# A change to a kernel

A Trainium2 kernel in Tile. Each change is traced through the code before it is run; then its result is given, and at the end why.

## The inputs

From the reference program:

~~~python
kernel_name = 'mk_conv_preact_d2_conv_nchw8_5b6c1f'
def setup_inputs(seed: int = 0):
    np.random.seed(seed)
    _w = jnp.asarray
    def _rec_inputs():
        import jax
        import jax.numpy as jnp
        _gk = jax.random.key(seed)
        x = 0.4999 + 0.2886 * jax.random.normal(jax.random.fold_in(_gk, 1), (32, 8, 256, 256), jnp.float32)
        return x
    x = _rec_inputs()
    def _L0_conv_setup():
        import jax, jax.numpy as jnp
        import numpy as np
        B, C_IN, C_OUT, HID, H, W = (32, 8, 8, 128, 256, 256)
        R, EPS, BETA, STEPS = (3.9, 0.3, 0.15, 15)
        GATE_HID = 8
        def _conv(x, w, b=None, groups=1):
            kh, kw = (w.shape[-2], w.shape[-1])
            y = jax.lax.conv_general_dilated(x, w, window_strides=(1, 1), padding=[(kh // 2, kh // 2), (kw // 2, kw // 2)], dimension_numbers=('NCHW', 'OIHW', 'NCHW'), feature_group_count=groups)
            if b is not None:
                y = y + b[None, :, None, None]
            return y
        key = jax.random.key(seed)
        ks = jax.random.split(key, 10)
        x = jax.random.uniform(ks[0], (B, C_IN, H, W), dtype=jnp.float32)
        K_raw = jnp.abs(jax.random.uniform(ks[1], (C_OUT, 1, 3, 3), dtype=jnp.float32))
        K_local = K_raw / K_raw.sum(axis=(-1, -2), keepdims=True)
        s = 0.05
        Wp = jax.random.normal(ks[2], (HID, C_IN, 3, 3), dtype=jnp.float32) * s
        bp = jax.random.normal(ks[3], (HID,), dtype=jnp.float32) * s
        Wu = jax.random.normal(ks[4], (C_OUT, HID, 1, 1), dtype=jnp.float32) * s
        bu = jax.random.normal(ks[5], (C_OUT,), dtype=jnp.float32) * s
        gate_in = C_IN + 2 * C_OUT
        Wg1 = jax.random.normal(ks[6], (GATE_HID, gate_in, 3, 3), dtype=jnp.float32) * s
        bg1 = jax.random.normal(ks[7], (GATE_HID,), dtype=jnp.float32) * s
        Wg2 = jax.random.normal(ks[8], (C_OUT, GATE_HID, 1, 1), dtype=jnp.float32) * s
        bg2 = jax.random.normal(ks[9], (C_OUT,), dtype=jnp.float32) * s
        return dict(x=x, K_local=K_local, Wp=Wp, bp=bp, Wu=Wu, bu=bu, Wg1=Wg1, bg1=bg1, Wg2=Wg2, bg2=bg2)
    _L0_conv_all = _L0_conv_setup()
    _L0_conv_in = {k: v for k, v in _L0_conv_all.items() if k in ('K_local', 'Wp', 'bp', 'Wu', 'bu', 'Wg1', 'bg1', 'Wg2', 'bg2', )}
    del _L0_conv_all
    def _L1_conv_setup():
        import jax
        import jax.numpy as jnp
        from jax import lax
        import numpy as np
        MAX_Q = 127.0
        def _quantize(v, scale):
            return jnp.clip(jnp.round(v * scale), -MAX_Q, MAX_Q)
        key = jax.random.key(seed)
        kx, kw, kb = jax.random.split(key, 3)
        x = jax.random.normal(kx, (32, 8, 384, 384), dtype=jnp.float32)
        weight = jax.random.normal(kw, (8, 8, 3, 3), dtype=jnp.float32) * 0.1
        bias = jax.random.normal(kb, (8,), dtype=jnp.float32) * 0.01
        return {'x': x, 'weight': weight, 'bias': bias}
    _L1_conv_all = _L1_conv_setup()
    _L1_conv_in = {k: v for k, v in _L1_conv_all.items() if k in ('weight', 'bias', )}
    del _L1_conv_all
    return {
        "x": x,
        "L0_conv_K_local": _L0_conv_in["K_local"],
        "L0_conv_Wp": _L0_conv_in["Wp"],
        "L0_conv_bp": _L0_conv_in["bp"],
        "L0_conv_Wu": _L0_conv_in["Wu"],
        "L0_conv_bu": _L0_conv_in["bu"],
        "L0_conv_Wg1": _L0_conv_in["Wg1"],
        "L0_conv_bg1": _L0_conv_in["bg1"],
        "L0_conv_Wg2": _L0_conv_in["Wg2"],
        "L0_conv_bg2": _L0_conv_in["bg2"],
        "L1_conv_weight": _L1_conv_in["weight"],
        "L1_conv_bias": _L1_conv_in["bias"],
    }
~~~

## The kernel

This version passes the check below.

~~~python
from contextlib import ExitStack
import numpy as np
import concourse.bass as bass
import concourse.tile as tile
from concourse import mybir
from concourse._compat import with_exitstack
F32 = mybir.dt.float32
BF16 = mybir.dt.bfloat16
F32R = mybir.dt.float32r
AF = mybir.ActivationFunctionType
ALU = mybir.AluOpType
AX = mybir.AxisListType
DRAM = bass.MemoryType.DRAM
PSUM = bass.MemoryType.PSUM
P = 128
C = 8
H = W = 256
HID = 128
R_CML, EPS_CML, BETA, STEPS = 3.9, 0.3, 0.15, 15
GN_EPS = 1e-5
MAX_Q = 127.0
ROUND = 1.5 * 2.0**23
NB = 19
STEP = 14
PW = W + 2
PROWS = 268
ROW = 2 * C * W
PART = PROWS * C * W
R4 = 32
NT = 9
TSTEP = 28
NJ = W // 4
GB = 4
NBUF = 3 * GB
FLOOR = -1.0e12
K_M, K_SEL, K_MASK, K_JUNK, K_GRP = 0, 384, 512, 514, 516
K_COLS = 520
NT8 = 8
def _constants():
    r, c = np.arange(P) // C, np.arange(P) % C
    k = np.zeros((P, K_COLS), np.float32)
    for dy in range(3):
        k[:, K_M + dy * P : K_M + (dy + 1) * P] = r[:, None] - r[None, :] == dy - 1
    same = (c[:, None] // 2) == (c[None, :] // 2)
    k[:, K_SEL : K_SEL + P] = same / 32.0
    k[:, K_MASK + 0] = r >= 1
    k[:, K_MASK + 1] = r <= 4
    q = np.arange(P) // R4
    k[:, K_JUNK + 0] = q >= 1
    k[:, K_JUNK + 1] = q == 0
    for g in range(4):
        k[:, K_GRP + g] = c // 2 == g
    return k
def _patches(kl):
    q, r = np.arange(P) // R4, 2 * (np.arange(P) % 16) + np.arange(P) // 16 % 2
    dq, ky = q[:, None] - q[None, :], r[:, None] - r[None, :] + 1
    upper = (q >= 2)[:, None] & np.ones((P, P), bool)
    kxs = [dq + 2, dq, np.where(upper, dq - 2, dq + 4)]
    out, centre = np.zeros((P, kl.shape[0], 3, P), np.float32), np.zeros((P, 3, P), np.float32)
    for i, kx in enumerate(kxs):
        ok = (kx >= 0) & (kx <= 2) & (ky >= 0) & (ky <= 2)
        for c in range(kl.shape[0]):
            out[:, c, i, :] = np.where(ok, kl[c][ky.clip(0, 2), kx.clip(0, 2)], 0.0)
        centre[:, i, :] = (kx == 1) & (ky == 1)
    return out, centre
@with_exitstack
def kernel_body(
    ctx: ExitStack,
    tc: tile.TileContext,
    x: bass.AP,
    konst: bass.AP,
    kloc: bass.AP,
    kcen: bass.AP,
    wp: bass.AP,
    wu: bass.AP,
    wg1: bass.AP,
    wg2: bass.AP,
    w1: bass.AP,
    bp: bass.AP,
    bvec: bass.AP,
    out: bass.AP,
):
    nc = tc.nc
    B = x.shape[0]
    V, S, G, T = nc.vector, nc.scalar, nc.gpsimd, nc.tensor
    def dram_ap(t, offset, dims):
        return bass.AP(t.tensor, t.offset + offset, dims)
    cp = ctx.enter_context(tc.tile_pool(name="const", bufs=1))
    dp = ctx.enter_context(tc.tile_pool(name="scratch", bufs=1, space=DRAM))
    masks = cp.tile([P, 2], F32, name="masks")
    sel = cp.tile([P, P], F32, name="sel")
    avg = cp.tile([P, P], F32, name="avg")
    mhalf = cp.tile([P, 4], F32, name="mhalf")
    lw = cp.tile([P, C, 3, P], F32, name="lw")
    junk = cp.tile([P, 2], F32, name="junk")
    grp = cp.tile([P, 4], F32, name="grp")
    mean_x = cp.tile([P, B, 4], F32, name="mean_x")
    rstd_x = cp.tile([P, B, 4], F32, name="rstd_x")
    gw = cp.tile([96, 2, 3, 32], F32, name="gw")
    gw2 = cp.tile([P, P], F32, name="gw2")
    qw = cp.tile([P, 3, P], BF16, name="qw")
    wp_hi = cp.tile([P, 3, HID], F32R, name="wp_hi")
    wp_lo = cp.tile([P, 3, HID], F32R, name="wp_lo")
    wu_z = cp.tile([HID, 56], F32, name="wu_z")
    bp_sb = cp.tile([P, 1], F32, name="bp_sb")
    bv = cp.tile([P, 4], F32, name="bv")
    sw = cp.tile([P, 1], F32, name="sw")
    mean_y = cp.tile([P, B], F32, name="mean_y")
    rstd_y = cp.tile([P, B], F32, name="rstd_y")
    dev_y = cp.tile([P, B], F32, name="dev_y")
    zt = cp.tile([P, 64], F32, name="zt")
    xp_s = [dp.tile([PROWS, 2, C, W], F32, name=f"xp_s{i}") for i in range(NBUF)]
    gs_s = [dp.tile([3, PROWS, C, W], F32, name=f"gs_s{i}") for i in range(NBUF)]
    y_s = [dp.tile([PROWS, C, W], F32, name=f"y_s{b}") for b in range(B)]
    with tc.tile_pool(name="prep", bufs=1) as pp, tc.tile_pool(name="prep2", bufs=2) as pp2:
        kt = pp.tile([P, K_COLS], F32, name="kt")
        nc.sync.dma_start(kt, konst)
        nc.sync.dma_start(lw, kloc)
        kc = pp.tile([P, 3, P], F32, name="kc")
        nc.sync.dma_start(kc, kcen)
        nc.sync.dma_start(gw, wg1)
        g2 = pp.tile([P, C], F32, name="g2")
        nc.sync.dma_start(g2, wg2)
        wl = pp.tile([P, 72], F32, name="wl")
        nc.sync.dma_start(wl, w1)
        wp32 = pp.tile([P, 3, HID], F32, name="wp32")
        nc.sync.dma_start(wp32, wp)
        V.tensor_copy(wp_hi, wp32)
        V.tensor_tensor(wp_lo, wp32, wp_hi.bitcast(F32), ALU.subtract)
        G.memset(wu_z, 0.0)
        nc.sync.dma_start(wu_z[:, 24:32], wu)
        nc.sync.dma_start(bp_sb, bp)
        nc.sync.dma_start(bv, bvec)
        G.memset(zt, 0.0)
        borders = []
        for t, at, n, w, rows in (
            *((t, 0, 2 * C, W, ((0, 1), (257, 1))) for t in xp_s),
            *((t, j * PART, C, W, ((0, 1), (257, 1))) for t in gs_s for j in range(3)),
            *((t, 0, C, W, ((0, 1), (257, 5), (262, 5), (267, 1))) for t in y_s),
        ):
            k = 64
            for row, m in rows:
                borders.append(
                    (
                        dram_ap(t, at + row * n * w, [[w, m * n], [k, w // k], [1, k]]),
                        zt[: m * n, :k].unsqueeze(1).to_broadcast([m * n, w // k, k]),
                    )
                )
        for _ in range(2 * NBUF):
            nc.scalar.dma_start(*borders.pop(0))
        V.tensor_copy(masks, kt[:, K_MASK : K_MASK + 2])
        V.tensor_copy(junk, kt[:, K_JUNK : K_JUNK + 2])
        V.tensor_copy(grp, kt[:, K_GRP : K_GRP + 4])
        V.tensor_copy(sel, kt[:, K_SEL : K_SEL + P])
        G.memset(avg, 1.0 / P)
        G.memset(mhalf, -0.5)
        lin = -R_CML * (1.0 - BETA)
        V.tensor_scalar(kc, kc, lin * (1.0 - EPS_CML), None, ALU.mult)
        for c in range(C):
            V.scalar_tensor_tensor(lw[:, c], lw[:, c], lin * EPS_CML, kc, ALU.mult, ALU.add)
        def blocks(dst, src, off):
            for dy in range(3):
                t = kt[:, K_M + dy * P : K_M + (dy + 1) * P].rearrange("p (r o) -> p r o", o=C)
                w = src[:, off(dy) : off(dy) + C].unsqueeze(1).to_broadcast([P, 16, C])
                if dy == 0:
                    V.tensor_tensor(dst.rearrange("p (r o) -> p r o", o=C), t, w, ALU.mult)
                else:
                    tmp = pp2.tile([P, P], F32, name="tmp", tag="tmp")
                    V.tensor_tensor(tmp.rearrange("p (r o) -> p r o", o=C), t, w, ALU.mult)
                    V.tensor_tensor(dst, dst, tmp, ALU.add)
        V.tensor_tensor(
            gw2.rearrange("p (r o) -> p r o", o=C),
            kt[:, K_M + P : K_M + 2 * P].rearrange("p (r o) -> p r o", o=C),
            g2.unsqueeze(1).to_broadcast([P, 16, C]),
            ALU.mult,
        )
        wmax = pp.tile([P, 1], F32, name="wmax")
        V.tensor_reduce(wmax, wl, AX.X, ALU.max, apply_absolute_value=True)
        wall = pp.tile([P, 1], F32, name="wall")
        G.partition_all_reduce(wall, wmax, P, bass.bass_isa.ReduceOp.max)
        V.reciprocal(sw, wall)
        V.tensor_scalar(sw, sw, MAX_Q, None, ALU.mult)
        V.tensor_scalar(wl, wl, sw, None, ALU.mult)
        V.tensor_scalar(wl, wl, ROUND, ROUND, ALU.add, ALU.subtract)
        V.tensor_scalar(wl, wl, MAX_Q, -MAX_Q, ALU.min, ALU.max)
        for dx in range(3):
            t32 = pp2.tile([P, P], F32, name="t32", tag="t32")
            blocks(t32, wl, lambda dy: (dy * 3 + dx) * C)
            V.tensor_copy(qw[:, dx, :], t32)
    with ExitStack() as one:
        one.enter_context(tc.manual_schedule(engines={mybir.EngineType.PE}))
        pool = lambda name, bufs, **kw: one.enter_context(
            tc.tile_pool(name=name, bufs=bufs, reuse_waits="tile", **kw)
        )
        hp, xp, sp2, gp, gip = pool("hp", 4), pool("xp", 2), pool("sp2", 1), pool("gp", 3), pool("gip", 2)
        st, wk, np_ = pool("st", 2), pool("wk", 2), pool("np", 1)
        ps_u, ps_a, ps_m = pool("ps_u", 3, space=PSUM), pool("ps_a", 1, space=PSUM), pool("ps_m", 1, space=PSUM)
        LOW, HIGH = slice(0, 64), slice(64, P)
        def unit():
            return ps_u.tile([P, 2, 512], F32, name="pt", tag="pt")
        def mark():
            one_ = ps_m.tile([P, 1], F32, name="mark", tag="mark")
            T.matmul(one_[HIGH], qw[HIGH, 0, HIGH], qw[HIGH, 0, 0:1], start=True, stop=True)
        fixed = lambda shape, name, dt=F32: np_.tile(shape, dt, name=name)
        hi, lo = fixed([P, 2, 2, W], "hi", F32R), fixed([P, 2, 2, W], "lo", F32R)
        ims = [fixed([P, 2, 8, PW], f"im{i}", F32R) for i in range(2)]
        for t in ims:
            for w in (0, PW - 1):
                G.memset(t[:, :, :, w].bitcast(F32), 0.0)
        TU = 2 * NT
        m_a = [fixed([P, TU, NJ + 2], f"m_a{i}") for i in range(2)]
        m_b = [fixed([P, TU, NJ + 1], f"m_b{i}") for i in range(2)]
        d_a = [fixed([P, TU, NJ], f"d_a{i}") for i in range(4)]
        d_b = [fixed([P, TU, NJ + 1], f"d_b{i}") for i in range(4)]
        for t in m_a:
            G.memset(t[:, :, 0], 0.0)
            G.memset(t[:, :, NJ + 1], 0.0)
        for t in d_b:
            G.memset(t[:, :, 0], 0.0)
            G.memset(t[:, :, NJ], 0.0)
        def normalise(jobs):
            def begin(b, gs):
                xrs = []
                for g in gs:
                    xr = xp.tile([P, 2, 2, W], F32, name="xr", tag="xr")
                    nc.sync.dma_start(
                        xr.rearrange("p c h w -> p (c h) w"),
                        dram_ap(x, (b * C + 2 * g) * H * W, [[W, P], [P * W, 4], [1, W]]),
                    )
                    xrs.append(xr)
                return b, gs, xrs
            def take(b, gs, xrs):
                mv = st.tile([P, 2, 2], F32, name="mv", tag="mv")
                stats = st.tile([P, 2, 2, 6], F32, name="stats", tag="stats")
                for i, xr in enumerate(xrs):
                    for j in range(2):
                        V.bn_stats(stats[:, i, j, :], xr[:, j].rearrange("p h w -> p (h w)"))
                    V.bn_aggr(mv[:, i, :], stats[:, i].rearrange("p j s -> p (j s)"))
                return b, gs, xrs, mv
            def scale(b, gs, xrs, mv):
                n = len(gs)
                m = mean_x[:, b, gs[0] : gs[0] + n]
                pm = unit()[:, 0, :]
                T.matmul(pm[:, 0:n], avg, mv[:, :n, 0], start=True, stop=True)
                V.tensor_copy(m, pm[:, 0:n])
                e = st.tile([P, 2], F32, name="e", tag="e")[:, :n]
                V.tensor_tensor(e, mv[:, :n, 0], m, ALU.subtract)
                V.tensor_tensor(e, e, e, ALU.mult)
                V.tensor_tensor(e, e, mv[:, :n, 1], ALU.add)
                return e
            def stores(b, g, xq):
                for h in range(2):
                    nc.sync.dma_start(
                        dram_ap(
                            gs_s[b % NBUF],
                            ((1 + P * h) * C + 2 * g) * W,
                            [[C * W, P], [W, 2], [1, W]],
                        ),
                        xq[:, :, h].rearrange("p c q j -> p c (q j)"),
                    )
                for h in range(2):
                    for j, src in enumerate((hi, lo)):
                        nc.sync.dma_start(
                            dram_ap(
                                xp_s[b % NBUF],
                                (1 + P * h) * ROW + (C * j + 2 * g) * W,
                                [[ROW, P], [W, 2], [1, W]],
                            ),
                            src.bitcast(F32)[:, :, h, :],
                        )
                ready.add((b, g))
            def end(b, gs, xrs, e):
                n = len(gs)
                pv = unit()[:, 0, :]
                T.matmul(pv[:, 0:n], avg, e, start=True, stop=True)
                rstd = rstd_x[:, b, gs[0] : gs[0] + n]
                V.tensor_scalar(rstd, pv[:, 0:n], GN_EPS, None, ALU.add)
                G.tensor_tensor(rstd, rstd, mhalf[:, 0:n], ALU.pow)
                for g, xr in zip(gs, xrs):
                    flat = xr.rearrange("p c h w -> p (c h w)")
                    V.tensor_scalar(
                        flat, flat, mean_x[:, b, g : g + 1], rstd_x[:, b, g : g + 1],
                        ALU.subtract, ALU.mult,
                    )
                    xq = sp2.tile([P, 2, 2, 4, NJ], F32, name="xq", tag="xq")
                    S.activation(
                        xq.rearrange("p c h q j -> p (c h) q j"),
                        xr.rearrange("p c h (j q) -> p (c h) q j", q=4),
                        AF.Copy,
                    )
                    V.tensor_copy(hi, xr)
                    G.tensor_tensor(lo, xr, hi.bitcast(F32), ALU.subtract)
                    yield 0.05
                    stores(b, g, xq)
                    yield 0.05
            ahead = None
            for job in [*jobs, None]:
                now = begin(*job) if job else None
                yield 0.05
                if ahead:
                    e = scale(*ahead)
                    yield 0.1
                    yield from end(*ahead[:3], e)
                ahead = take(*now) if job else None
                yield 0.05
        NG = B // GB
        ready = set()
        def lattice(g):
            def load(u):
                c, out, dmas = u % C, [], []
                assert all((u // C * GB + i, c // 2) in ready for i in range(GB))
                for s in range(2):
                    i = (2 * u + s) % 4
                    da, db = d_a[i], d_b[i]
                    for k in range(2):
                        src = gs_s[((u // C) * GB + 2 * s + k) % NBUF]
                        ts = slice(NT * k, NT * k + NT)
                        for i in range(8):
                            q, odd = divmod(i, 2)
                            dims = [[2 * C * W, 16], [TSTEP * C * W, NT], [1, NJ]]
                            dmas.append(
                                (
                                    da[16 * i : 16 * i + 16, ts, :],
                                    dram_ap(src, ((1 + odd) * C + c) * W + q * NJ, dims),
                                )
                            )
                    dmas.append((db[R4:, :, 0:NJ], da[: P - R4, :, :]))
                    dmas.append((db[:R4, :, 1 : 1 + NJ], da[P - R4 :, :, :]))
                    out.append((da, db))
                return out, dmas
            def begin(ds, s):
                da, db = ds[s]
                for ts in (slice(0, 10), slice(10, TU)):
                    if s == 0:
                        to, d = m_a[0][:, ts, 1 : 1 + NJ], da
                    else:
                        to, d = m_b[1][:, ts, :], db
                    V.scalar_tensor_tensor(to, d[:, ts, :], 1.0, d[:, ts, :], ALU.subtract, ALU.mult)
                    for t in (da, db):
                        S.activation(t[:, ts, :], t[:, ts, :], AF.Copy, scale=BETA)
            def store(b, c, fmt, t, k):
                dmas = []
                for q in range(4):
                    o = 1 if fmt == "b" and q == 0 else 0
                    phase = (q if fmt == "a" else (q + 3) % 4) * NJ
                    for odd in range(2):
                        part = R4 * q + 16 * odd
                        dst = dram_ap(
                            gs_s[b % NBUF],
                            PART + ((3 + odd) * C + c) * W + phase,
                            [[2 * C * W, 14], [TSTEP * C * W, NT], [1, NJ]],
                        )
                        dmas.append((dst, t[part + 1 : part + 15, NT * k : NT * k + NT, o : o + NJ]))
                qs = ((0, 4, 0, 0),) if fmt == "a" else ((0, 1, 3, 1), (1, 4, 0, 0))
                for i, row, tile_ in ((0, 0, 0), (15, H - 2, NT - 1)):
                    for q0, q1, phase, o in qs:
                        dst = dram_ap(
                            gs_s[b % NBUF],
                            PART + ((1 + row) * C + c) * W + phase * NJ,
                            [[NJ, q1 - q0], [C * W, 2], [1, NJ]],
                        )
                        dmas.append(
                            (dst, t[R4 * q0 + i : R4 * q1 : 16, NT * k + tile_, o : o + NJ])
                        )
                return dmas
            def background(n):
                for _ in range(min(n, len(later))):
                    nc.sync.dma_start(*later.pop(0))
                    n -= 1
                    issued[0] += 1
                if g == 0 and units.keys() - {0}:
                    for _ in range(min(n, len(borders))):
                        nc.sync.dma_start(*borders.pop(0))
            def exchange(t):
                t = t.rearrange("p (k t) j -> p k (t j)", k=2)
                n = (NT - 1) * (NJ + 2)
                above, below = slice(0, n), slice(NJ + 2, NJ + 2 + n)
                nc.sync.dma_start(t[0::16, :, below], t[14::16, :, above])
                nc.sync.dma_start(t[15::16, :, above], t[1::16, :, below])
            JOBS = ((0, 5), (5, 10), (10, 14), (14, 18))
            HALVES = ((slice(0, 10), 5), (slice(10, 18), 4))
            def half(c, step, s, d, m_a, m_b):
                a2b = (step + s) % 2 == 0
                n = NJ + 1 if a2b else NJ
                k = 0 if a2b else 1
                two = [unit(), unit()]
                def blocks(j, diagonal, first):
                    t0, t1 = JOBS[j]
                    pt = two[j // 2][:, j % 2, : (t1 - t0) * n].rearrange("p (t j) -> p t j", j=n)
                    own = m_a[:, t0:t1, 1 : 2 + NJ] if a2b else m_b[:, t0:t1, 0:NJ]
                    beside = m_a[:, t0:t1, 0 : 1 + NJ] if a2b else m_b[:, t0:t1, 1 : 1 + NJ]
                    if diagonal:
                        parts = ((LOW, LOW, k, own), (HIGH, HIGH, k, own))
                    elif a2b:
                        parts = ((LOW, HIGH, k, own), (HIGH, LOW, 2, beside))
                    else:
                        parts = ((HIGH, LOW, k, own), (LOW, HIGH, 2, beside))
                    for src, dst, w, rhs in parts:
                        T.matmul(pt[dst], lw[src, c, w, dst], rhs[src], start=first, stop=not first)
                for o, dg, first in ((1, 0, True), (3, 2, True), (0, 1, False), (2, 3, False)):
                    blocks(o, False, first)
                    blocks(dg, True, first)
                    if (o, dg) != (2, 3):
                        mark()
                gts = []
                for pt, (ts, w) in zip(two, HALVES):
                    gt = gp.tile([P, 10 * (NJ + 1)], F32, name="gt", tag="gt")[:, : 2 * w * n]
                    V.scalar_tensor_tensor(
                        gt.rearrange("p (u c) -> p u c", u=2), pt[:, :, : w * n], FLOOR,
                        d[:, ts, :].rearrange("p (u t) j -> p u (t j)", u=2), ALU.max, ALU.add,
                    )
                    gts.append(gt.rearrange("p (t j) -> p t j", j=n))
                for gt, (ts, w) in zip(gts, HALVES):
                    if step == STEPS - 1:
                        V.tensor_scalar(d[:, ts, :], gt, 0.0001, 1.0 - 0.0001, ALU.max, ALU.min)
                        continue
                    to = m_b[:, ts, :] if a2b else m_a[:, ts, 1 : 1 + NJ]
                    V.scalar_tensor_tensor(to, gt, 1.0, gt, ALU.subtract, ALU.mult)
                if step == STEPS - 1:
                    return a2b
                if a2b:
                    edge = m_b[:, :, 0 : NJ + 1 : NJ]
                    G.tensor_tensor(edge, edge, junk.unsqueeze(1).to_broadcast([P, TU, 2]), ALU.mult)
                else:
                    exchange(m_a)
                return a2b
            if g == 0:
                units[0], dmas = load(0)
                for d in dmas:
                    nc.sync.dma_start(*d)
                for s in range(2):
                    begin(units[0], s)
            for c in range(C):
                u = g * C + c
                for step in range(STEPS):
                    if step == 7 and u + 1 < NG * C:
                        units[u + 1], dmas = load(u + 1)
                        later.extend(dmas)
                    if step == STEPS - 1:
                        background(len(later))
                    for s in range(2):
                        d = units[u][s][1 if (step + s) % 2 == 0 else 0]
                        a2b = half(c, step, s, d, m_a[s], m_b[s])
                        if step == STEPS - 1:
                            for k in range(2):
                                later.extend(store(g * GB + 2 * s + k, c, "b" if a2b else "a", d, k))
                            if u + 1 in units:
                                begin(units[u + 1], s)
                        background(4)
                        yield 2.05
            stored[g] = issued[0] + len(later)
            if g == NG - 1:
                background(len(later))
        ORDER = ((0, 4, 1, 5), (2, 6, 3, 7))
        def rows(b, t):
            im = ims[(NT8 * b + t) % 2]
            for k in range(2):
                for q in range(2):
                    nc.sync.dma_start(
                        im.bitcast(F32)[64 * q : 64 * q + 48, k, :, 1 : 1 + W],
                        dram_ap(
                            xp_s[b % NBUF], (32 * t + 16 * k + 8 * q) * ROW, [[W, 48], [ROW, 8], [1, W]]
                        ),
                    )
            return im
        loaded = {}
        def nca(b):
            def hidden(pair):
                ph = unit()
                for dx in range(3):
                    for w in (wp_hi, wp_lo):
                        for i, rhs in enumerate(pair):
                            T.matmul(
                                ph[:, i, :].rearrange("p (h w) -> p h w", w=W),
                                w[64 * i : 64 * i + 48, dx, :],
                                rhs[:, :, dx : dx + W],
                                start=(dx == 0 and w is wp_hi),
                                stop=(dx == 2 and w is wp_lo),
                            )
                h = hp.tile([P, 2, 512], F32, name="h", tag="h")
                S.activation(h.rearrange("p i c -> p (i c)"), ph.rearrange("p i c -> p (i c)"), AF.Relu, bias=bp_sb)
                return h[:, 0, :], h[:, 1, :]
            pend = done = None
            def drain():
                acc, t, i, hs = pend
                for g in range(4):
                    T.matmul(
                        acc[32 * g : 32 * g + 32], wu_z[:, 24 - 8 * i : 56 - 8 * i], hs[4 * g + i],
                        start=(i == 0), stop=(i == 3),
                    )
                if i == 3:
                    o = wk.tile([P, 2, W], F32, name="nca", tag="nca", bufs=2)
                    S.activation(
                        o.rearrange("p k (q j) -> p k q j", q=4),
                        acc.rearrange("p (k j q) -> p k q j", k=2, q=4),
                        AF.Sigmoid, bias=bv[:, 2:3],
                    )
                    return (
                        dram_ap(
                            gs_s[b % NBUF],
                            2 * PART + (32 * t + 1) * C * W,
                            [[W, P], [16 * C * W, 2], [1, W]],
                        ),
                        o,
                    )
            ahead = loaded.pop(b, None) or rows(b, 0)
            for t in range(NT8):
                im = ahead
                acc = ps_a.tile([P, 512], F32, name="acc", tag="acc")
                for i in range(4):
                    hs = {}
                    for n in (i, i + 4):
                        hs[n], hs[n + 8] = hidden([im[64 * q : 64 * q + 48, :, n, :] for q in range(2)])
                        if n == 0:
                            if t < NT8 - 1:
                                ahead = rows(b, t + 1)
                            elif all((b + 1, g) in ready for g in range(4)):
                                loaded[b + 1] = rows(b + 1, 0)
                        yield 1.4
                    if i == 2 and done:
                        nc.sync.dma_start(*done)
                        done = None
                    if pend:
                        done = drain() or done
                    pend = (acc, t, i, hs)
                    yield 0.9
            done = drain()
            yield 0.9
            nc.sync.dma_start(*done)
        def scales(b):
            sc = st.tile([P, 3], F32, name="sc", tag="sc")
            pick = st.tile([P, 4], F32, name="pick", tag="pick")
            for i, t in enumerate((mean_x, rstd_x)):
                V.tensor_tensor(pick, t[:, b, :], grp, ALU.mult)
                V.tensor_reduce(sc[:, i : i + 1], pick, AX.X, ALU.add)
            V.reciprocal(sc[:, 2:3], sc[:, 1:2])
            return sc
        def inputs(b, t):
            src = gs_s[b % NBUF]
            gin = gip.tile([96, 8, W], F32, name="gin", tag="gin")
            gnc = gip.tile([48, 8, W], F32, name="gnc", tag="gnc")
            for j, to in enumerate((gin[:48], gin[48:], gnc)):
                nc.sync.dma_start(
                    to, dram_ap(src, j * PART + 32 * t * C * W, [[W, 48], [4 * C * W, 8], [1, W]])
                )
            return gin, gnc
        def blend(b, t):
            src = gs_s[b % NBUF]
            mix = gip.tile([P, 3, 2, W], F32, name="mix", tag="mix", bufs=1)
            for k in range(2):
                nc.sync.dma_start(
                    mix[:, :, k, :],
                    dram_ap(src, (32 * t + 16 * k + 1) * C * W, [[W, P], [PART, 3], [1, W]]),
                )
            return mix
        flat = lambda t: t.rearrange("p k w -> p (k w)")
        def arrange(sc, mix):
            d = wk.tile([P, 512], F32, name="d", tag="d", bufs=1)
            f = wk.tile([P, 512], F32, name="f", tag="f", bufs=1)
            halves = (slice(0, W), slice(W, 512))
            S.activation(f, flat(mix[:, 0]), AF.Identity, bias=sc[:, 0:1], scale=sc[:, 2:3])
            for k, cols in enumerate(halves):
                G.tensor_tensor(d[:, cols], mix[:, 1, k], mix[:, 2, k], ALU.subtract)
            for k, cols in enumerate(halves):
                G.tensor_tensor(f[:, cols], f[:, cols], mix[:, 2, k], ALU.add)
            return d, f
        staged = {}
        def begin_gate(b):
            return scales(b), (inputs(b, 0), blend(b, 0))
        PARTS = (
            (1, slice(0, 256), slice(0, 256)),
            (0, slice(64, 256), slice(0, 192)),
            (0, slice(1, 64), slice(192, 255)),
            (2, slice(0, 192), slice(64, 256)),
            (2, slice(192, 255), slice(1, 64)),
        )
        def gate(b):
            stats = st.tile([P, NT8, 6], F32, name="st_y", tag="st_y")
            mx = st.tile([P, NT8], F32, name="mx", tag="mx")
            mn = st.tile([P, NT8], F32, name="mn", tag="mn")
            def opened(pg, r1):
                for i in range(4):
                    col = slice(32 * i, 32 * i + 32)
                    T.matmul(pg[col], gw2[:, col], r1, start=True, stop=True)
                gt = wk.tile([P, 512], F32, name="gate", tag="gate", bufs=1)
                S.activation(gt, pg, AF.Sigmoid, bias=bv[:, 1:2])
                return gt
            def mixed(gt, d, f):
                y = wk.tile([P, 512], F32, name="y", tag="y", bufs=2)
                phased = lambda t: t.rearrange("p (k q j) -> p k q j", k=2, q=4)
                V.tensor_tensor(gt, gt, d, ALU.mult)
                V.tensor_tensor(
                    y.rearrange("p (k j q) -> p k q j", k=2, q=4), phased(gt), phased(f), ALU.add
                )
                return y
            def measured(t, y):
                V.bn_stats(stats[:, t, :], y)
            def extremes(t, y):
                V.tensor_reduce(mx[:, t : t + 1], y, AX.X, ALU.max)
                V.tensor_reduce(mn[:, t : t + 1], y, AX.X, ALU.min)
                nc.sync.dma_start(
                    dram_ap(y_s[b], (32 * t + 1) * C * W, [[W, P], [16 * C * W, 2], [1, W]]),
                    y.rearrange("p (k w) -> p k w", w=W),
                )
            if b not in staged:
                staged[b] = begin_gate(b)
                yield 2.0
            sc, ahead = staged.pop(b)
            last = None
            for t in range(NT8 + 1):
                while chores:
                    chores.pop(0)()
                now = {}
                two = unit()
                if last:
                    now["gt"] = opened(two[:, 1, :], last["r1"])
                    now["was"] = last
                if t < NT8:
                    (gin, gnc), mix = ahead
                    if t < NT8 - 1:
                        now["ahead"] = [inputs(b, t + 1)]
                    elif (b + 1) % GB:
                        staged[b + 1] = [inputs(b + 1, 0)]
                    pa = two[:, 0, :]
                    three = pa.rearrange("p (k w) -> p k w", w=W)
                    for j, src in enumerate((gin, gnc)):
                        rows_ = src.shape[0]
                        for n, (dx, to, of) in enumerate(PARTS):
                            for i in range(4):
                                T.matmul(
                                    three[32 * i : 32 * i + 32, :, to],
                                    gw[:rows_, j, dx, :], src[:, i::4, of],
                                    start=(j == 0 and n == 0), stop=(j == 1 and n == len(PARTS) - 1),
                                )
                    r1 = wk.tile([P, 512], F32, name="r1", tag="r1", bufs=1)
                    S.activation(r1, pa, AF.Relu, bias=bv[:, 0:1])
                    now["r1"], now["t"], now["mix"] = r1, t, mix
                def mix_(now):
                    was = now["was"]
                    was["y"] = mixed(now["gt"], *was["df"])
                def arrange_(now):
                    now["df"] = arrange(sc, now["mix"])
                def blend_(now):
                    if now["t"] < NT8 - 1:
                        now["ahead"].append(blend(b, now["t"] + 1))
                    elif (b + 1) % GB:
                        staged[b + 1] = scales(b + 1), (*staged[b + 1], blend(b + 1, 0))
                def measured_(now):
                    measured(now["was"]["t"], now["was"]["y"])
                def extremes_(now):
                    extremes(now["was"]["t"], now["was"]["y"])
                steps = []
                if last:
                    steps.append(mix_)
                if t < NT8:
                    steps += [arrange_, blend_]
                if last:
                    steps += [measured_, extremes_]
                chores.extend([lambda f=f, now=now: f(now) for f in steps])
                if sums:
                    chores.append(sums.pop(0))
                last = now
                yield 2.3 if t < NT8 else 0.9
                while t < NT8 - 1 and len(now.get("ahead", ())) < 2 and chores:
                    chores.pop(0)()
                ahead = now.get("ahead")
            while chores:
                chores.pop(0)()
            mv = st.tile([P, 2], F32, name="mv_y", tag="mv_y")
            e = st.tile([P, 1], F32, name="e2", tag="e2")
            m, rstd = mean_y[:, b : b + 1], rstd_y[:, b : b + 1]
            def total(a):
                pm = unit()[:, 0, :]
                T.matmul(pm[:, 0:1], sel, a, start=True, stop=True)
                return pm[:, 0:1]
            def gather():
                V.bn_aggr(mv, stats.rearrange("p k s -> p (k s)"))
            def means():
                V.tensor_copy(m, total(mv[:, 0:1]))
                V.tensor_tensor(e, mv[:, 0:1], m, ALU.subtract)
                V.tensor_tensor(e, e, e, ALU.mult)
                V.tensor_tensor(e, e, mv[:, 1:2], ALU.add)
            def deviations():
                V.tensor_scalar(rstd, total(e), GN_EPS, None, ALU.add)
                G.tensor_tensor(rstd, rstd, mhalf[:, 0:1], ALU.pow)
                d = st.tile([P, 2], F32, name="dv", tag="dv")
                V.tensor_reduce(d[:, 0:1], mx, AX.X, ALU.max)
                V.tensor_reduce(d[:, 1:2], mn, AX.X, ALU.min)
                V.tensor_scalar(d, d, m, None, ALU.subtract)
                V.tensor_scalar(d[:, 1:2], d[:, 1:2], -1.0, None, ALU.mult)
                V.tensor_tensor(d[:, 0:1], d[:, 0:1], d[:, 1:2], ALU.max)
                V.tensor_tensor(dev_y[:, b : b + 1], d[:, 0:1], rstd, ALU.mult)
            sums.extend((gather, means, deviations))
        def chain(*gens):
            for gen in gens:
                yield from gen
        def together(main, t_main, filler, t_filler):
            done_m = done_f = 0.0
            for w in main:
                done_m += w
                if chores:
                    chores.pop(0)()
                while filler and done_f * t_main < done_m * t_filler:
                    try:
                        done_f += next(filler)
                    except StopIteration:
                        filler = None
            if filler:
                for _ in filler:
                    pass
        def both(a, t_a, b, t_b):
            done_a = done_b = 0.0
            while a or b:
                if b is None or a and done_a * t_b <= done_b * t_a:
                    w = next(a, None)
                    if w is None:
                        a = None
                        continue
                    done_a += w
                else:
                    w = next(b, None)
                    if w is None:
                        b = None
                        continue
                    done_b += w
                yield w
        def prep(g, groups=((0,), (1,), (2,), (3,))):
            return normalise([(b, gs) for gs in groups for b in range(g * GB, g * GB + GB)])
        def images(f, g):
            for b in range(g * GB, g * GB + GB):
                yield from f(b)
        units, later, issued, stored, sums, chores = {}, [], [0], {}, [], []
        def after(g, gen):
            while issued[0] < stored[g]:
                yield 4.0
            yield from gen
        T_NCA, T_GATE, T_PREP, T_LATTICE = 473.6, 77.2, 4.8, 8 * 30 * 2.05
        for _ in prep(0, ((0,),)):
            pass
        for g in range(NG):
            fill, t = images(nca, g), T_NCA
            if g:
                fill, t = both(fill, t, after(g - 1, images(gate, g - 1)), T_GATE), t + T_GATE
            if g + 1 < NG:
                fill, t = both(fill, t, prep(g + 1), T_PREP), t + T_PREP
            if g == 0:
                fill, t = chain(prep(0, ((1,), (2,), (3,))), fill), t + 3.6
            together(lattice(g), T_LATTICE, fill, t)
            while borders:
                nc.sync.dma_start(*borders.pop(0))
        for _ in images(gate, NG - 1):
            pass
        while sums:
            sums.pop(0)()
    with ExitStack() as two:
        two.enter_context(tc.manual_schedule())
        pool = lambda name, bufs, **kw: two.enter_context(
            tc.tile_pool(name=name, bufs=bufs, reuse_waits="tile", **kw)
        )
        tp, qp, op, sp, yp = pool("tp", 2), pool("qp", 1), pool("op", 4), pool("sp", 1), pool("yp", 4)
        ps = pool("ps", 8, space=PSUM)
        def load(b):
            y = yp.tile([P, NB, W], F32, name="yb", tag="yb")
            (nc.sync if b < 4 else nc.scalar).dma_start(
                y, dram_ap(y_s[b], 0, [[W, P], [STEP * C * W, NB], [1, W]])
            )
            return y
        ys = {b: load(b) for b in range(4)}
        gmax = sp.tile([P, 1], F32, name="gmax")
        V.tensor_reduce(gmax, dev_y, AX.X, ALU.max)
        gall = sp.tile([P, 1], F32, name="gall")
        G.partition_all_reduce(gall, gmax, P, bass.bass_isa.ReduceOp.max)
        sx = sp.tile([P, 1], F32, name="sx")
        V.reciprocal(sx, gall)
        V.tensor_scalar(sx, sx, MAX_Q, None, ALU.mult)
        inv = sp.tile([P, 1], F32, name="inv")
        V.tensor_tensor(inv, sx, sw, ALU.mult)
        V.reciprocal(inv, inv)
        qs = sp.tile([P, B], F32, name="qs")
        V.tensor_scalar(qs, rstd_y, sx, None, ALU.mult)
        qwm = sp.tile([P, 2, 3, P], BF16, name="qwm")
        for i in range(2):
            V.tensor_scalar(qwm[:, i], qw, masks[:, i : i + 1], None, ALU.mult)
        qt = [[qp.tile([P, n, PW], BF16, name=f"qt{i}{j}") for j, n in enumerate((10, 9))] for i in range(2)]
        for t in (*qt[0], *qt[1]):
            G.memset(t[:, :, 0], 0.0)
            G.memset(t[:, :, PW - 1], 0.0)
        HALVES = ((0, 10), (10, NB))
        def scaled(b, y, h):
            h0, h1 = HALVES[h]
            t = tp.tile([P, 10, W], F32, name="tq", tag="tq")[:, : h1 - h0, :]
            V.tensor_scalar(
                t, y[:, h0:h1, :], mean_y[:, b : b + 1], qs[:, b : b + 1], ALU.subtract, ALU.mult
            )
            V.tensor_scalar(t, t, ROUND, ROUND - MAX_Q, ALU.add, ALU.max)
            return t
        def quantised(b, t, h):
            for k0, k1 in ((0, 10),) if h == 0 else ((0, 8), (8, 9)):
                V.tensor_scalar(
                    qt[b % 2][h][:, k0:k1, 1 : 1 + W], t[:, k0:k1, :], ROUND + MAX_Q, ROUND,
                    ALU.min, ALU.subtract,
                )
        def convolved(b, h):
            h0, h1 = HALVES[h]
            o = op.tile([P, 10, W], F32, name="ob", tag="ob")
            for k0 in range(0, h1 - h0, 2):
                n = min(2, h1 - h0 - k0)
                pt = ps.tile([P, 512], F32, name="pt2", tag="pt2")
                pt = pt[:, : n * W].rearrange("p (k w) -> p k w", w=W)
                runs = [(0, n, qw)]
                if h0 + k0 == 0:
                    runs = [(0, 1, qwm[:, 0]), (1, n, qw)]
                elif h0 + k0 == NB - 1:
                    runs = [(0, 1, qwm[:, 1])]
                for i, j, w in runs:
                    for dx in range(3):
                        T.matmul(
                            pt[:, i:j, :], w[:, dx, :],
                            qt[b % 2][h][:, k0 + i : k0 + j, dx : dx + W],
                            start=(dx == 0), stop=(dx == 2),
                        )
                S.activation(o[:, k0 : k0 + n, :], pt, AF.Identity, bias=bv[:, 3:4], scale=inv)
            return o
        def store(queue, b, o, h, ks):
            for k in ks:
                rows = STEP if k < NB - 1 else 4
                queue.dma_start(
                    dram_ap(out, b * C * H * W + STEP * k * W, [[W, rows], [H * W, C], [1, W]]),
                    o[C : C + rows * C, k - HALVES[h][0], :],
                )
        last = None
        for b in range(B + 1):
            if b < B:
                y = ys[b]
                ts = [scaled(b, y, h) for h in range(2)]
                for h in range(2):
                    quantised(b, ts[h], h)
            if last:
                i, os_ = last
                yi = ys.pop(i)
                for h, (h0, h1) in enumerate(HALVES):
                    o = os_[h][:, : h1 - h0, :]
                    V.tensor_tensor(o, o, yi[:, h0:h1, :], ALU.add)
                store(nc.sync, i, os_[0], 0, range(0, 10))
                store(nc.sync, i, os_[1], 1, range(10, 13))
            done = last
            if b < B:
                last = b, [convolved(b, h) for h in range(2)]
            if done:
                i, os_ = done
                store(nc.scalar, i, os_[1], 1, range(13, NB))
                if i + 4 < B:
                    ys[i + 4] = load(i + 4)
def kernel(
    x, L0_conv_K_local, L0_conv_Wp, L0_conv_bp, L0_conv_Wu, L0_conv_bu, L0_conv_Wg1, L0_conv_bg1,
    L0_conv_Wg2, L0_conv_bg2, L1_conv_weight, L1_conv_bias,
):
    import concourse.bacc as bacc
    from concourse.bass_utils import run_bass_kernel_spmd
    a = np.asarray
    rep = lambda v: np.tile(v, (16, 1))
    kloc, kcen = _patches(a(L0_conv_K_local).reshape(C, 3, 3))
    g5 = a(L0_conv_Wg1).reshape(C, 3, C, 3, 3).transpose(1, 3, 2, 4, 0)
    wg1 = np.zeros((96, 2, 3, 32), np.float32)
    for src, at, j in ((0, 0, 0), (1, 48, 0), (2, 0, 1)):
        for ro in range(4):
            to = C * ro
            wg1[at + to : at + to + 24, j, :, to : to + C] = g5[src].reshape(24, 3, C)
    w1 = a(L1_conv_weight).transpose(1, 2, 3, 0).reshape(C, 72)
    w24 = a(L0_conv_Wp).transpose(2, 1, 3, 0)
    wp = np.zeros((P, 3, HID), np.float32)
    for q in (0, 64):
        wp[q : q + 48] = np.stack([w24, w24], axis=1).reshape(48, 3, HID)
    bvec = np.stack([a(L0_conv_bg1), a(L0_conv_bg2), a(L0_conv_bu), a(L1_conv_bias)], axis=1)
    ins = {
        "x": a(x),
        "konst": _constants(),
        "kloc": kloc,
        "kcen": kcen,
        "wp": wp,
        "wu": a(L0_conv_Wu).reshape(C, HID).T,
        "wg1": wg1,
        "wg2": rep(a(L0_conv_Wg2).reshape(C, C).T),
        "w1": rep(w1),
        "bp": a(L0_conv_bp).reshape(HID, 1),
        "bvec": rep(bvec),
    }
    ins = {k: np.ascontiguousarray(v) for k, v in ins.items()}
    nc = bacc.Bacc("TRN2", target_bir_lowering=False, num_devices=1)
    aps = [
        nc.dram_tensor(f"in_{k}_dram", v.shape, mybir.dt.from_np(v.dtype), kind="ExternalInput").ap()
        for k, v in ins.items()
    ]
    aps.append(nc.dram_tensor("out_0_dram", a(x).shape, F32, kind="ExternalOutput").ap())
    with tile.TileContext(nc) as tc:
        kernel_body(tc, *aps)
    r = run_bass_kernel_spmd(nc, [{f"in_{k}_dram": v for k, v in ins.items()}], core_ids=[0])
    return r.results[0]["out_0_dram"]
~~~

## The check

Each version is built for the chip and then run in the instruction-level simulator with its race detector on. The run must end, and the outputs must be finite and agree with the reference within bounds. A version can fail by a data race, a semaphore race, a deadlock, NaN or inf, wrong values, a read of memory that it has not written, or a refusal by the build. The simulator fills memory that was never written with NaN and refuses most reads of bytes that still belong to an earlier tile. Tile gives a tile its slot at its first write; tiles of one tag take their slots in the order in which the code first writes them, while other ready work may be reordered; a deadlock over slots is found when the kernel is built.

## Change 1, to the kernel above

~~~diff
--- before.py
+++ after.py
@@ -194,13 +194,11 @@
         )
         hp, xp, sp2, gp, gip = pool("hp", 4), pool("xp", 2), pool("sp2", 1), pool("gp", 3), pool("gip", 2)
         st, wk, np_ = pool("st", 2), pool("wk", 2), pool("np", 1)
-        ps_u, ps_a, ps_m = pool("ps_u", 3, space=PSUM), pool("ps_a", 1, space=PSUM), pool("ps_m", 1, space=PSUM)
+        ps_u, ps_a = pool("ps_u", 3, space=PSUM), pool("ps_a", 2, space=PSUM)
         LOW, HIGH = slice(0, 64), slice(64, P)
         def unit():
             return ps_u.tile([P, 2, 512], F32, name="pt", tag="pt")
-        def mark():
-            one_ = ps_m.tile([P, 1], F32, name="mark", tag="mark")
-            T.matmul(one_[HIGH], qw[HIGH, 0, HIGH], qw[HIGH, 0, 0:1], start=True, stop=True)
+        LANDED = mybir.DependencyInfo(mybir.DependencyClass.Sync, mybir.DependencyReason.DATA)
         fixed = lambda shape, name, dt=F32: np_.tile(shape, dt, name=name)
         hi, lo = fixed([P, 2, 2, W], "hi", F32R), fixed([P, 2, 2, W], "lo", F32R)
         ims = [fixed([P, 2, 8, PW], f"im{i}", F32R) for i in range(2)]
@@ -395,13 +393,17 @@
                         parts = ((LOW, HIGH, k, own), (HIGH, LOW, 2, beside))
                     else:
                         parts = ((HIGH, LOW, k, own), (LOW, HIGH, 2, beside))
-                    for src, dst, w, rhs in parts:
+                    return [
                         T.matmul(pt[dst], lw[src, c, w, dst], rhs[src], start=first, stop=not first)
+                        for src, dst, w, rhs in parts
+                    ]
+                turns = []
                 for o, dg, first in ((1, 0, True), (3, 2, True), (0, 1, False), (2, 3, False)):
-                    blocks(o, False, first)
-                    blocks(dg, True, first)
-                    if (o, dg) != (2, 3):
-                        mark()
+                    turn = blocks(o, False, first) + blocks(dg, True, first)
+                    if not first:
+                        for before in turns[len(turns) - 2]:
+                            tc.add_manual_dep(turn[0].ins, before.ins.name, LANDED, reason="rows landed")
+                    turns.append(turn)
                 gts = []
                 for pt, (ts, w) in zip(two, HALVES):
                     gt = gp.tile([P, 10 * (NJ + 1)], F32, name="gt", tag="gt")[:, : 2 * w * n]
~~~

### Trace

1. The diff, hunk by hunk.
- Hunk 1a: pool `ps_m` (1 buf, tag `mark`) is removed. `ps_a` (tag `acc`, `[P, 512]` F32) goes from 1 to 2 bufs. `ps_u` is unchanged.
- Hunk 1b: `mark()` is removed. It was one matmul into `one_[HIGH]` reading `qw[HIGH, ...]`. The new name `LANDED` has class `Sync` and reason `DATA`.
- Hunk 2a: the inner `blocks` in `half` now returns its two matmuls. Their operands are the same.
- Hunk 2b: the three `mark()` calls in each `half` are gone. The first matmul of turns 2 and 3 gets a manual edge to each of the four matmuls of `turns[len(turns) - 2]`. This touches the banks of `two[0]` and `two[1]` and the PE waits.

2. PSUM space. `unit()` is `[P, 2, 512]` F32, which is 4096 bytes per partition, or 2 banks. Before: 3 × 2 + 1 + 1 = 8 banks. After: 3 × 4096 + 2 × 2048 = 16384 bytes, which is 8 banks. That fills PSUM exactly and does not exceed it.

3. `acc` with two slots. `acc` for tile t is first written in `drain()` with i = 0 and `start=(i == 0)`, on four disjoint quadrants `acc[32 * g : 32 * g + 32]`. The sigmoid at `i == 3` of tile t−1 is traced before that first write. Tiles 0, 1, …, 7 can alternate between the slots. Each `start` clears its own bank and quadrant, so stale bits in either bank do no harm. A second slot only loosens a reuse wait, so it adds no cycle.

4. The banks written by each turn. `pt = two[j // 2][:, j % 2, ...]`, so j0 is A0 (`two[0]` bank 0), j1 is A1, j2 is B0 and j3 is B1. Below, rows is the `src` half (the PE row tile) and dst is the PSUM half. With a2b true:
- Turn 0, start: (rows LOW → A1 HIGH), (HIGH → A1 LOW), (LOW → A0 LOW), (HIGH → A0 HIGH).
- Turn 1, start: (LOW → B1 HIGH), (HIGH → B1 LOW), (LOW → B0 LOW), (HIGH → B0 HIGH).
- Turn 2, accumulate: (LOW → A0 HIGH), (HIGH → A0 LOW), (LOW → A1 LOW), (HIGH → A1 HIGH).
- Turn 3, accumulate: the same pattern on B0 and B1.

With a2b false the off-diagonal pair is issued in the other order, (HIGH → LOW) then (LOW → HIGH). The sets of writes are the same. The widths are 5 × 65 = 325 or 5 × 64 = 320 columns for j0 and j1, and 260 or 256 for j2 and j3, all within a bank.

5. Which pairs can collide? The Trainium skill, "PSUM — Partial Sum Buffer", says two TensorE writes from different row tiles of one tiling mode into one bank × quadrant raise a collision, and that software must synchronise them.
- Inside one turn, each bank gets one write on LOW and one on HIGH, so the quadrants are disjoint. The passing code has no `mark()` inside a turn, and the disjoint quadrants are what keeps it safe.
- Across turns, A0 HIGH is written by rows HIGH in turn 0 and by rows LOW in turn 2. A0 LOW, A1 LOW and A1 HIGH also change row tile between those turns.
- The B banks do the same between turns 1 and 3.
- Turns 0/1, 1/2 and 2/3 touch different units, so they cannot collide.

That leaves eight conflicting pairs per `half`: four between turns 0 and 2, and four between turns 1 and 3.

6. Do the new edges name the right turns? `turns.append(turn)` comes after the edges. At turn 2, `len(turns)` is 2 and the index is 0. At turn 3, `len(turns)` is 3 and the index is 1. Turns 0 and 1 have `first` true and get no edge. The indices match the conflicts of step 5 for the first `half` (step 0, s 0, a2b true), for a middle one (step 7, s 0, a2b false) and for the last (step 14, s 1, a2b false). The tuple of turns does not depend on the step.

7. Direction of the edge. The call is `add_manual_dep(turn[0].ins, before.ins.name, ...)`. The first argument is the instruction just traced, and the second names one traced earlier.
- Read as "first depends on second", the first matmul of turn 2 waits until all four of turn 0 have completed.
- Read the other way, a turn-0 matmul would wait on turn 2, which itself follows turn 0 through the accumulation on A0. That would be a cycle on the in-order PE.

The builder's code is not printed. The argument shapes fit the first reading, because the newest instruction is held as an object and the earlier one is looked up by name.

8. Only `turn[0]` carries the wait. Are `turn[1..3]` covered? The Trainium skill, "TensorE: Matmul & The Clock Gate", states that MATMULs start and end in strict program order and that only LDWEIGHTS is pulled ahead. PE is under `tc.manual_schedule(engines={...PE})`, so the order is as written. The three later matmuls start after `turn[0]`, which starts after turn 0 has completed. For example, (HIGH → A0 LOW) in turn 2 starts after (LOW → A0 LOW) of turn 0 has finished. A pulled-ahead LDWEIGHTS reads only `lw`, which is constant after prep.

9. Can the wait deadlock or be met by the wrong increment? PE waits on completions of its own earlier matmuls. Those depend only on `m_a`, `m_b` and a free `pt` slot, as before. Tile assigns the ticks, and PE completions arrive in order, so each wait value has a single producer. No explicit semaphore is written by hand.

10. What leaves with `mark()`?
- It read `qw`, which is still written in prep and read in phase two.
- Its output was never read.
- Successive marks wrote the same `mark` slot, so each mark could wait for the previous one. That kept turn 2 behind turn 0 and turn 3 behind turn 1, which are the orders the edges now state directly.
- No mark followed turn 3, so the boundary to the next `half`, to `hidden` and to `gate` never rested on one.

At that boundary a new `unit()` tile waits for the release of the old tile in its slot. That release follows the vector read `pt[:, :, : w * n]`, which follows all the matmuls into the tile.

11. Values. The flags, operands and matmul order are unchanged. `start=first` in turns 0 and 1 clears each bank half once, and turns 2 and 3 add onto set bits in the same columns. No `start` falls between them on those banks, so the sums are identical.

12. Weighing. Space fits at exactly 8 banks, the arithmetic is the same, and no new read is introduced. The riskiest new access is turn 2's write into A0 from the other row tile, now without a mark before it. It is closed by `tc.add_manual_dep(turn[0].ins, before.ins.name, LANDED, ...)` over `turns[len(turns) - 2]`, together with PE's in-order start. The remaining risks are possible only and depend on unprinted builder behaviour. They are a race report if the same-engine `Sync` edge yields no wait, and a build failure over the edge's direction or form. The version is expected to pass.

Verdict before the run: it passes the check (chance of passing: 77 in 100).

### Result

The version failed with a data race.

~~~text
PsumBankConflict: PSUM bank conflict (core 0): PE WRITE(pt_469) and the earlier PE WRITE(pt_469) both use PSUM bank 2, partitions 64-95, and nothing orders them: the earlier instruction is PE instruction #12 and engine PE is only synchronized with PE instructions through #8. PSUM collision: two Tensor Engine matmuls from different row tiles (stationary operands at SBUF partitions 64 and 0, tiling mode 64x64) write the same PSUM bank quadrant (partitions 64-127 and 64-127) without ordering. The PE array runs different row tiles of one tiling mode concurrently; on trn2 this is NRT error 1004 (PSUM_COLLISION) at 4 or more fp32 columns per matmul and silently wrong sums at 1-2 columns.
Prior Instruction I-474 :  PE Matmult out=[dt.float32@pt_469_set+65536:[[1024, 64], [1, 325]]] in=[dt.float32@m_a0_281_set+76033:[[1188, 64], [66, 5], [1, 65]], dt.float32@lw_64_set+196672:[[3072, 64], [1, 64]]] start_tensor_calc=True stop_tensor_calc=False tile_size=(64, 64) tile_position=(64, 64) 
Current Instruction I-479 :  PE Matmult out=[dt.float32@pt_469_set+65536:[[1024, 64], [1, 325]]] in=[dt.float32@m_a0_281_set+1:[[1188, 64], [66, 5], [1, 65]], dt.float32@lw_64_set+64:[[3072, 64], [1, 64]]] start_tensor_calc=False stop_tensor_calc=True tile_size=(64, 64) tile_position=(0, 64) 
~~~

## Trying a fix

The message sets I-479 against I-474. I-474 is the fourth matmul of turn 0: rows HIGH into `two[0]`, bank 0, partitions 64-127. I-479 is `turn[0]` of turn 2: rows LOW into the same bank half. Eight `avg` matmuls of the first `prep` precede turn 0, so turn 0 is PE #9 to #12, and PE is synchronised only through #8. None of the four `LANDED` edges gave a wait. Likely a same-engine edge between two matmuls leaves queue order only, which does not separate row tiles. Removing `mark()` removed the earlier ordering. Turn 3 has the same gap behind turn 1. A repair must pass completion through another engine. A Vector read of one column of both banks waits for all four matmuls, and the next writes wait for that read.

~~~diff
--- before.py
+++ after.py
@@ -199,5 +199,4 @@
         def unit():
             return ps_u.tile([P, 2, 512], F32, name="pt", tag="pt")
-        LANDED = mybir.DependencyInfo(mybir.DependencyClass.Sync, mybir.DependencyReason.DATA)
         fixed = lambda shape, name, dt=F32: np_.tile(shape, dt, name=name)
         hi, lo = fixed([P, 2, 2, W], "hi", F32R), fixed([P, 2, 2, W], "lo", F32R)
@@ -398,11 +397,10 @@
                         for src, dst, w, rhs in parts
                     ]
-                turns = []
                 for o, dg, first in ((1, 0, True), (3, 2, True), (0, 1, False), (2, 3, False)):
-                    turn = blocks(o, False, first) + blocks(dg, True, first)
                     if not first:
-                        for before in turns[len(turns) - 2]:
-                            tc.add_manual_dep(turn[0].ins, before.ins.name, LANDED, reason="rows landed")
-                    turns.append(turn)
+                        seen = st.tile([P, 2], F32, name="seen", tag="seen")
+                        V.tensor_copy(seen, two[o // 2][:, :, 0])
+                    blocks(o, False, first)
+                    blocks(dg, True, first)
                 gts = []
                 for pt, (ts, w) in zip(two, HALVES):
~~~

Turn 2 must overwrite column 0 of `two[0]` that Vector reads, and Vector must first see turn 0 complete; `two[1]` does the same for turns 1 and 3. Both `acc` slots stay and PSUM stays at 8 banks. `seen` adds two small SBUF slots, about 64 bytes per partition, to a nearly full budget. The main risk is a simulator objection to reading a sum before its `stop`, which the hardware allows when synchronised. Passing is more likely. Chance of passing: 79 in 100.

The patched version stopped with an error in the simulator.

~~~text
RuntimeError: Attempt to read from psum tensor pt_469 but that data is in the middle of an accumulation group. 
~~~

### A second try, on top of the first

The first try's cause stands, but its patch fell short: it brought this refusal itself, so its ordering was never judged. `V.tensor_copy(seen, two[o // 2][:, :, 0])` reads `pt_469` after turn 0, whose matmuls have `start=True`, `stop=False`. The `stop` comes only in turn 2, so the group is open at the read. The Vector step must therefore touch an SBUF operand instead. The last two matmuls of turn 0 read `JOBS[0]` of `m_a` or `m_b`, and both halves of turn 2's off-diagonal pair read it again. Column 1 lies in `own` and `beside` for both formats. Copying it onto itself on all partitions must wait for turn 0's reads, and turn 2 must wait for the copy. Row 10 serves turns 1 and 3 likewise.

~~~diff
--- before.py
+++ after.py
@@ -399,6 +399,6 @@
                 for o, dg, first in ((1, 0, True), (3, 2, True), (0, 1, False), (2, 3, False)):
                     if not first:
-                        seen = st.tile([P, 2], F32, name="seen", tag="seen")
-                        V.tensor_copy(seen, two[o // 2][:, :, 0])
+                        used = (m_a if a2b else m_b)[:, JOBS[o][0], 1:2]
+                        V.tensor_copy(used, used)
                     blocks(o, False, first)
                     blocks(dg, True, first)
~~~

Turn 0's two diagonal matmuls come last in it, so the copy's wait covers all four by PE's in-order completion; turn 2's first matmul then waits for the copied element. Turns 1 and 3 match. No open sum is read, no tile is added, PSUM stays at 8 banks, and an fp32 copy onto itself leaves finite values alone. What remains is whether the race detector credits the order carried through Vector, and a possible later fault not yet reached. Passing is likely. Chance of passing: 84 in 100.

The patched version passed the check.

The patched version passed, but it was not run on a chip. The patch cures the fault: Vector's copy carries a real wait in both pairs of turns. It gives up the direct PE edge, and turns 2 and 3 now also depend on Vector's queue. "A repair must pass completion through another engine" and "must therefore touch an SBUF operand" are too strong: the starting kernel's `mark()` orders them on PE and passes.

## Why change 1 failed

Two TensorE writes from different row tiles of one tiling mode into one bank × quadrant need software synchronisation, by the message and the Trainium skill, "PSUM — Partial Sum Buffer"; between two matmuls into one tile, as here, Tile adds queue order only. Before the change, `ps_m` had one slot, so each mark likely waited for the previous one to complete. Whether these writes would overlap on a chip, with turn 1's four matmuls between them, is not run.

The trace in hindsight. Steps 4 to 6 found the colliding pair correctly. Step 7 weighed only the direction of the edge and was the first to state the false wait: "the first matmul of turn 2 waits until all four of turn 0 have completed". Step 8 built on it with "`turn[0]`, which starts after turn 0 has completed", and step 9 repeated it with "PE waits on completions of its own earlier matmuls".

The printed code gave the warning. The passing kernel spends a whole PSUM bank and three matmuls per `half` on a tile that is never read. Step 10 saw its slot-reuse wait go, yet called these "the orders the edges now state directly". Both ends of each edge were on PE, and no printed line replaced the wait. Step 12 wrongly called turn 2's write into A0 "closed" by the edge, and listed this race as "possible only". The counts in steps 2 and 4 hold.

To carry over. When a change removes or replaces a wait between matmuls from different row tiles into one PSUM bank × quadrant, check that a completion wait still results; a manual edge with both ends on PE gave none here. Queue order alone does not separate those writes when both are in one tiling mode.
